# A change to a kernel

A Trainium2 kernel in raw Bass. Each change is traced through the code before it is run; then its result is given, and at the end why.

## The reference

~~~python
import numpy as np
import jax
import jax.numpy as jnp
def _softmax(x, axis=-1):
    return jax.nn.softmax(x, axis=axis)
def _gelu(x):
    return jax.nn.gelu(x, approximate=True)
def _silu(x):
    return jax.nn.silu(x)
def _sigmoid(x):
    return jax.nn.sigmoid(x)
def _layernorm(x, axis=-1, eps=1e-05):
    m = jnp.mean(x, axis=axis, keepdims=True)
    v = jnp.var(x, axis=axis, keepdims=True)
    return (x - m) / jnp.sqrt(v + eps)
def _scatter_add(tgt, idx, src, axis=0):
    return tgt.at[idx].add(src)
def _segment_sum(src, seg, n):
    return jax.ops.segment_sum(src, seg, n)
kernel_name = 'mk_adj_preln_d1_adj_r2_539ac5'
def setup_inputs(seed: int=0):
    np.random.seed(seed)
    _w = jnp.asarray
    def _rec_inputs():
        import jax
        import jax.numpy as jnp
        _gk = jax.random.key(seed)
        x = -0.0002928 + 1 * jax.random.normal(jax.random.fold_in(_gk, 1), (4096, 256), jnp.float32)
        _a = jax.random.bernoulli(jax.random.fold_in(_gk, 2), 0.00390625, (4096, 4096))
        adj = _a.astype(jnp.int32)
        return (x, adj)
    x, adj = _rec_inputs()
    def _L0_gnn_setup():
        import jax, jax.numpy as jnp
        import numpy as np
        N = 4096
        IN_F = 256
        OUT_F = 256
        ALPHA = 0.2
        NEG_INF = -9000000000000000.0
        key = jax.random.key(seed)
        k1, k2, k3, k4, k5 = jax.random.split(key, 5)
        x = jax.random.normal(k1, (N, IN_F), dtype=jnp.float32)
        adj = jax.random.randint(k2, (N, N), 0, 2, dtype=jnp.int32)
        W = jax.random.normal(k3, (OUT_F, IN_F), dtype=jnp.float32) / np.sqrt(IN_F)
        a1 = jax.random.normal(k4, (OUT_F,), dtype=jnp.float32) / np.sqrt(2 * OUT_F)
        a2 = jax.random.normal(k5, (OUT_F,), dtype=jnp.float32) / np.sqrt(2 * OUT_F)
        return {'x': x, 'adj': adj, 'W': W, 'a1': a1, 'a2': a2}
    _L0_gnn_all = _L0_gnn_setup()
    _L0_gnn_in = {k: v for k, v in _L0_gnn_all.items() if k in ('W', 'a1', 'a2')}
    del _L0_gnn_all
    return {'x': x, 'adj': adj, 'L0_gnn_W': _L0_gnn_in['W'], 'L0_gnn_a1': _L0_gnn_in['a1'], 'L0_gnn_a2': _L0_gnn_in['a2']}
def reference(x, adj, L0_gnn_W, L0_gnn_a1, L0_gnn_a2):
    import jax
    import jax.numpy as jnp
    def _L0_gnn_ref(x, adj, W, a1, a2):
        import jax, jax.numpy as jnp
        import numpy as np
        N = 4096
        IN_F = 256
        OUT_F = 256
        ALPHA = 0.2
        NEG_INF = -9000000000000000.0
        h = x @ W.T
        src = h @ a1
        dst = h @ a2
        e = jax.nn.leaky_relu(src[:, None] + dst[None, :], negative_slope=ALPHA)
        e = jnp.where(adj == 0, jnp.float32(NEG_INF), e)
        attention = jax.nn.softmax(e, axis=1)
        h_prime = attention @ h
        return h_prime
    h = jnp.maximum(_layernorm(x, axis=-1), 0.0)
    x = x + _L0_gnn_ref(h, adj, L0_gnn_W, L0_gnn_a1, L0_gnn_a2)
    return x
_drawn_inputs = setup_inputs
def setup_inputs(seed=0):
    import zlib
    import numpy as np
    out = dict(_drawn_inputs(seed))
    spreads = {}
    factors = {'L0_gnn_a1': 4.192}
    for name, (base, spread) in spreads.items():
        noise = np.random.default_rng([zlib.crc32(name.encode()), seed]).standard_normal(out[name].shape)
        drawn = base * np.exp(spread * noise) if base else spread * noise
        out[name] = jnp.asarray(drawn.astype(out[name].dtype))
    for name, factor in factors.items():
        out[name] = (out[name] * factor).astype(out[name].dtype)
    return out
~~~

## The kernel

This version passes the check below. Lines that stand in the diff are not repeated here, as marked.

~~~python
import concourse.bass as bass
from concourse import mybir
from contextlib import ExitStack
def gat_layer(nc, x, adj_t, w, w_t, a1, a2, out):
    fp32, fp16, u32 = mybir.dt.float32, mybir.dt.float16, mybir.dt.uint32
    ALU, ACT, AX = mybir.AluOpType, mybir.ActivationFunctionType, mybir.AxisListType
    P = 128
    N, F = x.shape
    T = N // P
    KC = F // P
# ... lines 11 to 16 stand in the diff
    HALF = RB // 2
    U = 8
    Q = T // U
    R = 4
    AHEAD = 2
    XB = 4
    CT = 512 // P
    CW = CT * P
# ... lines 25 to 33 stand in the diff
            return ctx.enter_context(nc.sbuf_tensor(name, shape, dt))
        def sem(name):
            return ctx.enter_context(nc.semaphore(name))
        x_sb = sb("x_sb", [P, T, F])
        h_sb = sb("h_sb", [P, T, FW])
        v_sb = sb("v_sb", [P, T, 2, F + 2], fp16)
        c_row = sb("c_row", [P, N])
        adj_sb = sb("adj_sb", [P, R, WG], u32)
        p_sb = sb("p_sb", [P, R, WG])
        p_hi = sb("p_hi", [P, R, WG], fp16)
        p_lo = sb("p_lo", [P, R, WG], fp16)
        rows_sb = sb("rows_sb", [P, RB, FD])
        ident = sb("ident", [P, P])
        ones = sb("ones", [P, P])
        w_nat = sb("w_nat", [P, KC, F])
        w_f = sb("w_f", [P, KC, FW])
        w_hi = sb("w_hi", [P, KC, FW], fp16)
# ... lines 51 to 63 stand in the diff
        moments = sb("moments", [P, T, 2])
        eps_sb = sb("eps_sb", [P, 1])
        std = sb("std", [P, T])
        rstd = sb("rstd", [P, T])
        shift = sb("shift", [P, T])
        hn_sb = sb("hn_sb", [P, R, F])
        hnt_hi = sb("hnt_hi", [P, R, F], fp16)
        hnt_lo = sb("hnt_lo", [P, R, F], fp16)
        d_part = sb("d_part", [P, 1])
        d_one = sb("d_one", [1, 1])
# ... lines 74 to 80 stand in the diff
        c_flat = nc.dram_tensor("c_flat", [T, P], fp32, kind="Internal").ap()
        ps = ctx.enter_context(nc.psum_tensor("ps", [P, 8, 512], fp32))
        bank_w, bank_d, bank_s = 0, 1, 2
        bank_t, bank_h = 4, 6
        x_loaded = [sem(f"x_loaded{m}") for m in range(T // XB)]
        w_loaded = sem("w_loaded")
        adj_loaded = [sem(f"adj_loaded{u}") for u in range(R)]
        consts_ready = sem("consts_ready")
        dve_step = sem("dve_step")
# ... lines 90 to 96 stand in the diff
        rstd_ready = sem("rstd_ready")
        std_ready = sem("std_ready")
        shift_ready = sem("shift_ready")
        hn_even_ready = sem("hn_even_ready")
        hn_odd_ready = sem("hn_odd_ready")
        hn_turned = sem("hn_turned")
        hnt_hi_ready = sem("hnt_hi_ready")
        hnt_lo_ready = sem("hnt_lo_ready")
        h_done = sem("h_done")
        h_kept = sem("h_kept")
        d_part_ready = sem("d_part_ready")
        d_turned = sem("d_turned")
        d_one_ready = sem("d_one_ready")
        d_spread = sem("d_spread")
        exp_bias_ready = sem("exp_bias_ready")
        g_ready = sem("g_ready")
        c_exp_ready = sem("c_exp_ready")
        c_col_exp_ready = sem("c_col_exp_ready")
        b_exp_ready = sem("b_exp_ready")
        c_col_ready = sem("c_col_ready")
# ... lines 117 to 123 stand in the diff
        slot_free = sem("slot_free")
        rows_done = sem("rows_done")
        rows_kept = sem("rows_kept")
        den_ready = sem("den_ready")
        inv_den_ready = sem("inv_den_ready")
        out_ready = sem("out_ready")
        last_stored = sem("last_stored")
        rows_free = sem("rows_free")
        c_all_turned = sem("c_all_turned")
        c_turned_kept = sem("c_turned_kept")
        c_flat_stored = sem("c_flat_stored")
        c_row_loaded = sem("c_row_loaded")
        out_stored = [sem(f"out_stored{k}") for k in range(RB)]
        x_v = x.rearrange("(t p) f -> p t f", p=P)
        w_v = w.rearrange("(c p) k -> p c k", p=P)
        w_tv = w_t.rearrange("(c p) o -> p c o", p=P)
        out_v = out.rearrange("(t p) f -> p t f", p=P)
        edges = adj_t.bitcast(u32)
        block = ctx.enter_context(nc.Block())
        @block.sync
        def _(sp):
            sp.dma_start(x_sb[:, 0:XB, :], x_v[:, 0:XB, :]).then_inc(x_loaded[0], 16)
            sp.dma_start(w_nat[:], w_v).then_inc(w_loaded, 16)
            sp.dma_start(w_f[:, :, 0:F], w_tv).then_inc(w_loaded, 16)
            for n, a in enumerate((a1, a2)):
                sp.dma_start(a_sb[:, :, n], a.rearrange("(c p) -> p c", p=P),
                             allow_slow_non_contiguous=True).then_inc(w_loaded, 16)
            for m in range(1, T // XB):
                sp.dma_start(x_sb[:, m * XB:(m + 1) * XB, :], x_v[:, m * XB:(m + 1) * XB, :])\
                  .then_inc(x_loaded[m], 16)
            def load_edges(u, t, g):
                sp.dma_start(adj_sb[:, u % R, :], edges[bass.ds(t * P, P), bass.ds(g * WG, WG)])\
                  .then_inc(adj_loaded[u % R], 16)
            def load_tiles(g, q, first):
                for u in range(U):
                    if u >= R or not first:
                        sp.wait_ge(weights_ready, g * T + q * U + (u - R + 1))
                    load_edges(u, q * U + u, g)
            load_tiles(0, 0, True)
            sp.wait_ge(c_turned_kept, 1)
            sp.dma_start(c_flat, c_turned[:]).then_inc(c_flat_stored, 16)
            sp.wait_ge(c_flat_stored, 16)
            sp.dma_start(c_row[:, WG:N], c_flat.rearrange("t p -> (t p)")[WG:N].partition_broadcast(P))\
              .then_inc(c_row_loaded, 16)
            with sp.Fori(1, Q) as q:
                load_tiles(0, q, False)
            with sp.Fori(1, NG) as g:
                with sp.Fori(0, Q) as q:
                    load_tiles(g, q, False)
            for k in range(RB):
                sp.wait_ge(out_ready, (NG - 1) * RB + k + 1)
                sp.dma_start(out_v[:, (NG - 1) * RB + k, :], rows_sb[:, k, 0:F]).then_inc(last_stored, 16)
            sp.wait_ge(last_stored, 16 * RB)
        @block.gpsimd
        def _(pool):
            nc.gpsimd.memset(ones[:], 1.0).then_inc(consts_ready, 1)
            nc.gpsimd.memset(eps_sb[:], EPS / HN_UP ** 2).then_inc(consts_ready, 1)
            pool.wait_ge(consts_ready, 2)
# ... lines 182 to 187 stand in the diff
                    pool.dma_start(out_v[:, bass.ds(g * RB + k, 1), :], rows_sb[:, k:k + 1, 0:F])\
                        .then_inc(out_stored[k], 16)
                for k in range(RB):
                    pool.wait_ge(out_stored[k], g * 16 + 16)
                    pool.sem_inc(rows_free, 1)
        @block.scalar
        def _(act):
            def std_of(m):
                act.wait_ge(moments_ready, (m + 1) * XB)
                nc.scalar.activation(std[:, m * XB:(m + 1) * XB], moments[:, m * XB:(m + 1) * XB, 1], ACT.Sqrt,
# ... lines 198 to 204 stand in the diff
                    act.wait_ge(hn_turned, t - R + 1)
                nc.scalar.activation(hn_sb[:, t % R, :], x_sb[:, t, :], ACT.Identity, bias=shift[:, t:t + 1],
# ... lines 207 to 216 stand in the diff
                    act.wait_ge(h_done, t - R + 1)
                nc.scalar.activation(hnt_hi[:, t % R, :], ps[:, bank_t + t % 2, 0:F], ACT.Relu).then_inc(hnt_hi_ready, 1)
                if t % 2 == 0 and t + 3 < T:
                    normalise_odd(t + 3)
                if t >= 1:
                    keep_h(t - 1)
                if t % XB == XB - 1 and t // XB + 2 < T // XB:
                    std_of(t // XB + 2)
            keep_h(T - 1)
            act.wait_ge(exp_bias_ready, 1)
# ... lines 227 to 267 stand in the diff
            def link(instruction):
                steps[0] += 1
                instruction.then_inc(dve_step, 1)
                dve.wait_ge(dve_step, steps[0])
            def stats_of(t):
                if t % XB == 0:
                    dve.wait_ge(x_loaded[t // XB], 16)
                nc.vector.bn_stats(stats[:, t, :], x_sb[:, t, :]).then_inc(stats_ready, 1)
            def gather(t):
                dve.wait_ge(stats_ready, t + 1)
                nc.vector.bn_aggr(moments[:, t, :], stats[:, t, :]).then_inc(moments_ready, 1)
            def rstd_of(m):
                dve.wait_ge(std_ready, m + 1)
                batch = slice(m * XB, (m + 1) * XB)
                nc.vector.reciprocal(rstd[:, batch], std[:, batch]).then_inc(rstd_ready, 1)
                dve.wait_ge(rstd_ready, m + 1)
                nc.vector.scalar_tensor_tensor(out=shift[:, batch], in0=moments[:, batch, 0], scalar=-1.0,
                                               in1=rstd[:, batch], op0=ALU.mult, op1=ALU.mult).then_inc(shift_ready, 1)
            def split_hn_lo(t):
                dve.wait_ge(hnt_hi_ready, t + 1)
                nc.vector.scalar_tensor_tensor(out=hnt_lo[:, t % R, :], in0=ps[:, bank_t + t % 2, 0:F], scalar=0.0,
                                               in1=hnt_hi[:, t % R, :], op0=ALU.max, op1=ALU.subtract)\
                    .then_inc(hnt_lo_ready, 1)
            def normalise_even(t):
                if t >= R:
                    dve.wait_ge(hn_turned, t - R + 1)
                nc.vector.tensor_scalar(hn_sb[:, t % R, :], x_sb[:, t, :], moments[:, t, 0:1], rstd[:, t:t + 1],
                                        ALU.subtract, ALU.mult).then_inc(hn_even_ready, 1)
            def moments_of_batch(m):
                for t in range(m * XB, (m + 1) * XB):
                    stats_of(t)
                    if t > m * XB:
                        gather(t - 1)
                gather(t)
# ... lines 302 to 336 stand in the diff
                    split_hn_lo(t - 1)
                if t + 2 * XB < T:
                    gather(t + 2 * XB)
            split_hn_lo(T - 1)
            dve.wait_ge(h_kept, T)
            nc.vector.tensor_reduce(d_part[:], h_sb[:, :, F + 1], AX.X, ALU.max).then_inc(d_part_ready, 1)
            dve.wait_ge(d_turned, 1)
            nc.vector.tensor_reduce(d_one[:], ps[0:1, bank_d, 0:P], AX.X, ALU.max).then_inc(d_one_ready, 1)
            dve.wait_ge(d_spread, 1)
            nc.vector.tensor_scalar(exp_bias[:, 1:2], exp_scale[:, 2:3], ps[:, bank_d, P:P + 1], -1.0, ALU.mult, ALU.mult)
# ... lines 347 to 378 stand in the diff
                nc.vector.tensor_scalar(den[:, bass.ds(g * RB + a, HALF)], rows_sb[:, a:a + HALF, F], den_scale[:, 0:1],
                                        None, ALU.mult).then_inc(den_ready, 1)
                dve.wait_ge(den_ready, g * 2 + (half + 1))
                nc.vector.reciprocal(inv_den[:, bass.ds(g * RB + a, HALF)], den[:, bass.ds(g * RB + a, HALF)])\
                    .then_inc(inv_den_ready, 1)
                dve.wait_ge(inv_den_ready, g * 2 + (half + 1))
            def rows_out(g, k):
                b = g * RB + k
                nc.vector.scalar_tensor_tensor(out=rows_sb[:, k:k + 1, 0:F], in0=rows_sb[:, k:k + 1, 0:F],
                                               scalar=inv_den[:, bass.ds(b, 1)], in1=x_sb[:, bass.ds(b, 1), :],
# ... lines 389 to 403 stand in the diff
                        for k in range(2 * (u - AHEAD - 1), 2 * (u - AHEAD)):
                            rows_out(g - 1, k)
# ... lines 406 to 418 stand in the diff
                link(nc.vector.tensor_scalar(den[:, b:b + 1], ps[:, k, F:FD], den_scale[:, 0:1], None, ALU.mult))
                link(nc.vector.reciprocal(inv_den[:, b:b + 1], den[:, b:b + 1]))
                if k == 0:
                    dve.wait_ge(rows_free, (NG - 1) * RB + RB)
                nc.vector.scalar_tensor_tensor(out=rows_sb[:, k, 0:F], in0=ps[:, k, 0:F], scalar=inv_den[:, b:b + 1],
                                               in1=x_sb[:, b, :], op0=ALU.mult, op1=ALU.add).then_inc(out_ready, 1)
        @block.tensor
        def _(pe):
            pe.sem_inc(slot_free, R)
            pe.wait_ge(w_loaded, 64)
            for c in range(KC):
                for o in range(KC):
                    last = nc.tensor.matmul(ps[:, bank_w, 2 * c:2 * c + 2], w_nat[:, o, c * P:(c + 1) * P], a_sb[:, o, :],
# ... lines 432 to 438 stand in the diff
                if t >= 2:
                    pe.wait_ge(hnt_lo_ready, t - 1)
                for c in range(KC):
                    last = nc.tensor.transpose(ps[:, bank_t + t % 2, c * P:(c + 1) * P],
                                               hn_sb[:, t % R, c * P:(c + 1) * P], ident[:])
                last.then_inc(hn_turned, 1)
            def project(t):
                pe.wait_ge(hnt_hi_ready, t + 1)
                if t >= 2:
                    pe.wait_ge(h_kept, t - 1)
                o = ps[:, bank_h + t % 2, 0:FW]
                for c in range(KC):
                    a = hnt_hi[:, t % R, c * P:(c + 1) * P]
                    nc.tensor.matmul(o, a, w_hi[:, c, :], start=(c == 0), stop=False)
                    nc.tensor.matmul(o, a, w_lo[:, c, :], start=False, stop=False)
                pe.wait_ge(hnt_lo_ready, t + 1)
                for c in range(KC):
                    last = nc.tensor.matmul(o, hnt_lo[:, t % R, c * P:(c + 1) * P], w_hi[:, c, :],
                                            start=False, stop=(c == KC - 1))
                last.then_inc(h_done, 1)
            def spread_s(t):
                o = ps[:, bank_s + t // CT, (t % CT) * P:(t % CT + 1) * P]
                for c in range(KC):
                    hi, lo = (part[:, t % R, c * P:(c + 1) * P] for part in (hnt_hi, hnt_lo))
                    nc.tensor.matmul(o, w1_hi[:, c, :], hi, start=(c == 0), stop=False)
                    nc.tensor.matmul(o, w1_lo[:, c, :], hi, start=False, stop=False)
                    last = nc.tensor.matmul(o, w1_hi[:, c, :], lo, start=False, stop=(c == KC - 1))
                last.then_inc(s_spread, 1)
            pe.wait_ge(consts_ready, 3)
            turn(0)
            pe.wait_ge(w_split, 1)
            for t in range(T):
                if t + 1 < T:
                    turn(t + 1)
                project(t)
                if t < RB:
                    spread_s(t)
            pe.wait_ge(d_part_ready, 1)
            nc.tensor.transpose(ps[0:1, bank_d, 0:P], d_part[:], ident[:]).then_inc(d_turned, 1)
            pe.wait_ge(d_one_ready, 1)
            nc.tensor.matmul(ps[:, bank_d, P:P + 1], ones[0:1, :], d_one[:], start=True, stop=True).then_inc(d_spread, 1)
# ... lines 480 to 490 stand in the diff
                    product(u, t, k, p_hi, 1, False, False)
                pe.wait_ge(p_lo_ready, n + (u + 1))
                for k in range(RB):
                    done = product(u, t, k, p_lo, 0, False, False)
                done.then_inc(slot_free, 1)
            def last_sums(t, n, g):
                pe.wait_ge(p_lo_ready, n + U)
                for k in range(RB):
                    for u in (U - 2, U - 1):
                        product(u, t + u, k, p_hi, 0, False, False)
                        product(u, t + u, k, p_hi, 1, False, False)
                        done = product(u, t + u, k, p_lo, 0, False, u == U - 1)
# ... lines 503 to 517 stand in the diff
                with pe.Fori(1, Q - 1) as q:
# ... lines 519 to 524 stand in the diff
def kernel(x, adj, L0_gnn_W, L0_gnn_a1, L0_gnn_a2):
    import numpy as np
    import concourse.bacc as bacc
    from concourse.bass_utils import run_bass_kernel_spmd as run
    w = np.asarray(L0_gnn_W)
    arrays = {
        "x": np.ascontiguousarray(x),
        "adj_t": np.ascontiguousarray(np.asarray(adj).T),
        "w": np.ascontiguousarray(w),
        "w_t": np.ascontiguousarray(w.T),
        "a1": np.ascontiguousarray(L0_gnn_a1),
        "a2": np.ascontiguousarray(L0_gnn_a2),
    }
    nc = bacc.Bacc("TRN2", target_bir_lowering=False, num_devices=1)
    args = [nc.dram_tensor(name, a.shape, mybir.dt.from_np(a.dtype), kind="ExternalInput").ap()
            for name, a in arrays.items()]
    out = nc.dram_tensor("out", arrays["x"].shape, mybir.dt.float32, kind="ExternalOutput").ap()
    gat_layer(nc, *args, out)
    return run(nc, [arrays], core_ids=[0]).results[0]["out"]
~~~

## The check

Each version is built for the chip and then run in the instruction-level simulator with its race detector on. The run must end, and the outputs must be finite and agree with the reference within bounds. A version can fail by a data race, a semaphore race, a deadlock, NaN or inf, wrong values, a read of memory that it has not written, or a refusal by the build. The simulator fills memory that was never written with NaN and refuses most reads of bytes that still belong to an earlier tile.

## Change 1, to the kernel above

~~~diff
--- before.py
+++ after.py
@@ -11,6 +11,7 @@
     FW = F + 2
     FD = F + 1
     EPS = 1e-5
+    W_PARTS = (slice(0, F), slice(F, FW))
     RB = 8
     NG = T // RB
     WG = RB * P
@@ -25,9 +26,9 @@
     HN_UP = 2.0 ** 11
     W_UP = 2.0 ** 15
     P_UP = 2.0 ** 15
-    V_DOWN = 2.0 ** -15
-    B_UP = 2.0 ** 14
-    DEN_OVER_NUM = B_UP * V_DOWN / (HN_UP * W_UP * V_DOWN * V_DOWN)
+    H_DOWN = 2.0 ** -15
+    ONE_UP = 2.0 ** 14
+    H_UP = HN_UP * W_UP * H_DOWN
     ctx = ExitStack()
     with ctx:
         def sb(name, shape, dt=fp32):
@@ -51,13 +52,14 @@
         w_lo = sb("w_lo", [P, KC, FW], fp16)
         a_sb = sb("a_sb", [P, KC, 2])
         squares = sb("squares", [P, KC, F])
+        squares_a = sb("squares_a", [P, KC, 2])
         sumsq = sb("sumsq", [P, 2])
         norms = sb("norms", [P, 2])
         inv_norms = sb("inv_norms", [P, 2])
         w_scale = sb("w_scale", [P, 2])
         w1_hi = sb("w1_hi", [P, KC, P], fp16)
         w1_lo = sb("w1_lo", [P, KC, P], fp16)
-        exp_scale = sb("exp_scale", [P, 3])
+        exp_scale = sb("exp_scale", [P, 4])
         exp_bias = sb("exp_bias", [P, 2])
         den_scale = sb("den_scale", [P, 1])
         stats = sb("stats", [P, T, nc.vector.BN_STATS_DIM])
@@ -74,7 +76,7 @@
         c_col = sb("c_col", [P, T])
         g_col = sb("g_col", [P, T])
         b_col = sb("b_col", [P, T])
-        bq_col = sb("bq_col", [P, T])
+        p_scale = sb("p_scale", [P, T])
         den = sb("den", [P, T])
         inv_den = sb("inv_den", [P, T])
         c_turned = sb("c_turned", [T, P])
@@ -90,7 +92,12 @@
         wa_done = sem("wa_done")
         sumsq_ready = sem("sumsq_ready")
         sumsq_summed = sem("sumsq_summed")
+        wa_kept = sem("wa_kept")
         norms_ready = sem("norms_ready")
+        w_scale_ready = sem("w_scale_ready")
+        w_hi_ready = sem("w_hi_ready")
+        half_weights_ready = sem("half_weights_ready")
+        half_hi_ready = sem("half_hi_ready")
         w_split = sem("w_split")
         stats_ready = sem("stats_ready")
         moments_ready = sem("moments_ready")
@@ -117,7 +124,9 @@
         s_spread = sem("s_spread")
         b_ready = sem("b_ready")
         v_hi_ready = sem("v_hi_ready")
-        v_lo_ready = sem("v_lo_ready")
+        v_lo_even_ready = sem("v_lo_even_ready")
+        v_lo_odd_ready = sem("v_lo_odd_ready")
+        v_ones_ready = sem("v_ones_ready")
         weights_ready = sem("weights_ready")
         p_hi_ready = sem("p_hi_ready")
         p_lo_ready = sem("p_lo_ready")
@@ -182,6 +191,12 @@
             nc.gpsimd.affine_select(out=ident[:], in_=ones[:], compare_op=ALU.is_equal, fill=0.0,
                                     base=0, pattern=[[-1, P]], channel_multiplier=1).then_inc(consts_ready, 1)
             pool.sem_inc(rows_free, RB)
+            nc.gpsimd.memset(v_sb[:, :, 0, F:FD], ONE_UP).then_inc(v_ones_ready, 1)
+            with pool.Fori(0, T // 2) as i:
+                t = i * 2 + 1
+                pool.wait_ge(v_hi_ready, i * 2 + 2)
+                nc.gpsimd.tensor_tensor(v_sb[:, bass.ds(t, 1), 1, 0:F], h_sb[:, bass.ds(t, 1), 0:F],
+                                        v_sb[:, bass.ds(t, 1), 0, 0:F], ALU.subtract).then_inc(v_lo_odd_ready, 1)
             with pool.Fori(0, NG - 1) as g:
                 for k in range(RB):
                     pool.wait_ge(out_ready, g * RB + (k + 1))
@@ -198,7 +213,8 @@
                                      bias=eps_sb[:, 0:1], scale=HN_UP ** -2).then_inc(std_ready, 1)
             def keep_h(t):
                 act.wait_ge(h_done, t + 1)
-                nc.scalar.activation(h_sb[:, t, :], ps[:, bank_h + t % 2, 0:FW], ACT.Copy).then_inc(h_kept, 1)
+                nc.scalar.activation(h_sb[:, t, :], ps[:, bank_h + t % 2, 0:FW], ACT.Copy, scale=H_DOWN)\
+                    .then_inc(h_kept, 1)
             def normalise_odd(t):
                 act.wait_ge(shift_ready, t // XB + 1)
                 if t >= R:
@@ -207,10 +223,17 @@
                                      scale=rstd[:, t:t + 1]).then_inc(hn_odd_ready, 1)
             act.wait_ge(consts_ready, 2)
             std_of(0)
+            act.wait_ge(w_loaded, 64)
+            nc.scalar.activation(squares[:], w_f[:, :, 0:F], ACT.Square, accum_out=sumsq[:, 0:1]).then_inc(sumsq_ready, 1)
+            act.wait_ge(wa_kept, 1)
+            nc.scalar.activation(squares_a[:], w_f[:, :, F:FW], ACT.Square, accum_out=sumsq[:, 1:2]).then_inc(sumsq_ready, 1)
             act.wait_ge(sumsq_summed, 1)
             nc.scalar.activation(norms[:], ps[:, bank_w, 8:10], ACT.Sqrt).then_inc(norms_ready, 1)
             normalise_odd(1)
             std_of(1)
+            act.wait_ge(w_scale_ready, 1)
+            for n, part in enumerate(W_PARTS):
+                nc.scalar.activation(w_hi[:, :, part], w_f[:, :, part], ACT.Copy, scale=w_scale[:, n:n + 1]).then_inc(w_hi_ready, 1)
             for t in range(T):
                 act.wait_ge(hn_turned, t + 1)
                 if t >= R:
@@ -227,41 +250,52 @@
             for m in range(WG // CW):
                 act.wait_ge(s_spread, (m + 1) * CT)
                 nc.scalar.activation(c_row[:, m * CW:(m + 1) * CW], ps[:, bank_s + m, :], ACT.Exp,
-                                     bias=exp_bias[:, 0:1], scale=exp_scale[:, 0:1]).then_inc(c_exp_ready, 1)
+                                     bias=exp_bias[:, 0:1], scale=exp_scale[:, 3:4]).then_inc(c_exp_ready, 1)
                 if m == 0:
                     nc.scalar.activation(g_col[:], h_sb[:, :, F + 1], ACT.Exp, bias=exp_bias[:, 0:1],
                                          scale=exp_scale[:, 1:2]).then_inc(g_ready, 1)
-            nc.scalar.activation(b_col[:], h_sb[:, :, F + 1], ACT.Exp, bias=exp_bias[:, 1:2],
-                                 scale=exp_scale[:, 2:3]).then_inc(b_exp_ready, 1)
+                    nc.scalar.activation(b_col[:], h_sb[:, :, F + 1], ACT.Exp, bias=exp_bias[:, 1:2],
+                                         scale=exp_scale[:, 2:3]).then_inc(b_exp_ready, 1)
             nc.scalar.activation(c_col[:], h_sb[:, :, F], ACT.Exp, bias=exp_bias[:, 0:1],
                                  scale=exp_scale[:, 0:1]).then_inc(c_col_exp_ready, 1)
             act.wait_ge(c_all_turned, 1)
             nc.scalar.activation(c_turned[:], ps[0:T, bank_w, 0:P], ACT.Copy).then_inc(c_turned_kept, 1)
-            def split_hi(u, n):
+            def split_hi(u, t, n):
                 act.wait_ge(weights_ready, n + (u + 1))
                 act.wait_ge(slot_free, n + (u + 1))
-                nc.scalar.activation(p_hi[:, u % R, :], p_sb[:, u % R, :], ACT.Copy, scale=P_UP)\
+                nc.scalar.activation(p_hi[:, u % R, :], p_sb[:, u % R, :], ACT.Copy, scale=p_scale[:, bass.ds(t, 1)])\
                     .then_inc(p_hi_ready, 1)
+            def split_first_halves():
+                for part, ready, done in ((slice(0, CW), half_weights_ready, half_hi_ready),
+                                          (slice(CW, WG), weights_ready, p_hi_ready)):
+                    act.wait_ge(ready, 1)
+                    nc.scalar.activation(p_hi[:, 0, part], p_sb[:, 0, part], ACT.Copy, scale=p_scale[:, 0:1]).then_inc(done, 1)
             def keep_rows(g):
                 for k in range(RB):
                     act.wait_ge(rows_free, g * RB + (k + 1))
                     act.wait_ge(rows_done, g * RB + (k + 1))
                     nc.scalar.activation(rows_sb[:, k, :], ps[:, k, 0:FD], ACT.Copy).then_inc(rows_kept, 1)
             act.wait_ge(b_ready, 1)
-            with act.Fori(0, Q) as q:
+            def tiles_group0(q, first):
                 for u in range(U):
                     t = q * U + u
-                    nc.scalar.activation(v_sb[:, bass.ds(t, 1), 0, 0:F], h_sb[:, bass.ds(t, 1), 0:F], ACT.Copy,
-                                         scale=bq_col[:, bass.ds(t, 1)]).then_inc(v_hi_ready, 1)
-                    split_hi(u, q * U)
+                    nc.scalar.activation(v_sb[:, bass.ds(t, 1), 0, 0:F], h_sb[:, bass.ds(t, 1), 0:F], ACT.Copy)\
+                        .then_inc(v_hi_ready, 1)
+                    if first and u == 0:
+                        split_first_halves()
+                    else:
+                        split_hi(u, t, q * U)
+            tiles_group0(0, True)
+            with act.Fori(1, Q) as q:
+                tiles_group0(q, False)
             with act.Fori(1, NG) as g:
                 for u in range(U):
                     if u == AHEAD:
                         keep_rows(g - 1)
-                    split_hi(u, g * T)
+                    split_hi(u, u, g * T)
                 with act.Fori(1, Q) as q:
                     for u in range(U):
-                        split_hi(u, g * T + q * U)
+                        split_hi(u, q * U + u, g * T + q * U)
         @block.vector
         def _(dve):
             steps = [0]
@@ -302,35 +336,31 @@
             moments_of_batch(0)
             dve.wait_ge(w_loaded, 64)
             dve.wait_ge(wa_done, 1)
-            nc.vector.tensor_tensor_reduce(out=squares[:], in0=w_f[:, :, 0:F], in1=w_f[:, :, 0:F], scale=1.0, scalar=0.0,
-                                           op0=ALU.mult, op1=ALU.add, accum_out=sumsq[:, 0:1])
-            link(nc.vector.tensor_copy(w_f[:, :, F:FW], ps[:, bank_w, 0:2 * KC].rearrange("p (c n) -> p c n", c=KC)))
-            nc.vector.tensor_tensor_reduce(out=squares[:, :, 0:2], in0=w_f[:, :, F:FW], in1=w_f[:, :, F:FW], scale=1.0,
-                                           scalar=0.0, op0=ALU.mult, op1=ALU.add,
-                                           accum_out=sumsq[:, 1:2]).then_inc(sumsq_ready, 1)
+            nc.vector.tensor_copy(w_f[:, :, F:FW], ps[:, bank_w, 0:2 * KC].rearrange("p (c n) -> p c n", c=KC))\
+                .then_inc(wa_kept, 1)
+            rstd_of(0)
+            normalise_even(0)
+            normalise_even(2)
             dve.wait_ge(norms_ready, 1)
             link(nc.vector.tensor_scalar(norms[:], norms[:], 1e-15, None, ALU.max))
             link(nc.vector.reciprocal(inv_norms[:], norms[:]))
-            link(nc.vector.tensor_scalar(w_scale[:], inv_norms[:], W_UP, None, ALU.mult))
-            for n, factor in enumerate((-0.8, 0.8, 0.2)):
-                nc.vector.tensor_scalar(exp_scale[:, n:n + 1], norms[:, 1:2], factor / (HN_UP * W_UP), None, ALU.mult)
-            link(nc.vector.tensor_scalar(den_scale[:], inv_norms[:, 0:1], 1.0 / 8.0, None, ALU.mult))
-            for n, (a, b) in enumerate(((0, F), (F, FW))):
-                link(nc.vector.tensor_scalar(w_hi[:, :, a:b], w_f[:, :, a:b], w_scale[:, n:n + 1], None, ALU.mult))
-                last = nc.vector.scalar_tensor_tensor(out=w_lo[:, :, a:b], in0=w_f[:, :, a:b], scalar=w_scale[:, n:n + 1],
-                                                      in1=w_hi[:, :, a:b], op0=ALU.mult, op1=ALU.subtract)
+            nc.vector.tensor_scalar(w_scale[:], inv_norms[:], W_UP, None, ALU.mult).then_inc(w_scale_ready, 1)
+            for n, factor in enumerate((-0.8, 0.8, 0.2, -0.8 * H_DOWN)):
+                nc.vector.tensor_scalar(exp_scale[:, n:n + 1], norms[:, 1:2], factor / H_UP, None, ALU.mult)
+            link(nc.vector.tensor_scalar(den_scale[:], inv_norms[:, 0:1], H_UP / ONE_UP, None, ALU.mult))
+            for n, part in enumerate(W_PARTS):
+                dve.wait_ge(w_hi_ready, n + 1)
+                last = nc.vector.scalar_tensor_tensor(out=w_lo[:, :, part], in0=w_f[:, :, part], scalar=w_scale[:, n:n + 1],
+                                                      in1=w_hi[:, :, part], op0=ALU.mult, op1=ALU.subtract)
             link(last)
             nc.vector.tensor_copy(w1_hi[:], w_hi[:, :, F:F + 1].to_broadcast([P, KC, P]))
             nc.vector.tensor_copy(w1_lo[:], w_lo[:, :, F:F + 1].to_broadcast([P, KC, P])).then_inc(w_split, 1)
             moments_of_batch(1)
-            rstd_of(0)
-            normalise_even(0)
-            normalise_even(2)
             for t in range(T):
-                if t % XB == 0 and t + XB < T:
+                if t % XB == XB - 2 and t + 2 < T:
                     rstd_of(t // XB + 1)
-                if t % 2 == 1 and t + 3 < T:
-                    normalise_even(t + 3)
+                if t % 2 == 0 and 2 <= t < T - 2:
+                    normalise_even(t + 2)
                 if t + 2 * XB < T:
                     stats_of(t + 2 * XB)
                 if t >= 1:
@@ -347,32 +377,35 @@
             nc.vector.tensor_scalar(exp_bias[:, 0:1], exp_scale[:, 0:1], ps[:, bank_d, P:P + 1], None, ALU.mult)\
                 .then_inc(exp_bias_ready, 1)
             for m in range(WG // CW):
+                part = slice(m * CW, (m + 1) * CW)
                 dve.wait_ge(c_exp_ready, m + 1)
-                first = c_row[:, m * CW:(m + 1) * CW]
-                link(nc.vector.tensor_scalar(first, first, 1.0, None, ALU.min))
-            dve.wait_ge(b_exp_ready, 1)
-            nc.vector.tensor_scalar(bq_col[:], b_col[:], V_DOWN, None, ALU.mult).then_inc(b_ready, 1)
-            link(nc.vector.tensor_scalar(v_sb[:, :, 0, F], b_col[:], B_UP, None, ALU.mult))
-            link(nc.vector.scalar_tensor_tensor(out=v_sb[:, :, 1, F], in0=b_col[:], scalar=B_UP, in1=v_sb[:, :, 0, F],
-                                                op0=ALU.mult, op1=ALU.subtract))
+                link(nc.vector.tensor_scalar(c_row[:, part], c_row[:, part], 1.0, None, ALU.min))
+                if m == 0:
+                    dve.wait_ge(g_ready, 1)
+                    dve.wait_ge(adj_loaded[0], 16)
+                nc.vector.scalar_tensor_tensor(out=p_sb[:, 0, part], in0=c_row[:, part], scalar=g_col[:, 0:1],
+                                               in1=adj_sb[:, 0, part], op0=ALU.max, op1=ALU.min)\
+                    .then_inc(weights_ready if m else half_weights_ready, 1)
+                if m == 0:
+                    dve.wait_ge(b_exp_ready, 1)
+                    nc.vector.tensor_scalar(p_scale[:], b_col[:], P_UP, None, ALU.mult).then_inc(b_ready, 1)
+            dve.wait_ge(b_ready, 1)
             dve.wait_ge(c_col_exp_ready, 1)
             nc.vector.tensor_scalar(c_col[:], c_col[:], 1.0, None, ALU.min).then_inc(c_col_ready, 1)
-            dve.wait_ge(g_ready, 1)
             def edge_weights(u, t, loads, g):
                 dve.wait_ge(adj_loaded[u % R], loads)
                 nc.vector.scalar_tensor_tensor(out=p_sb[:, u % R, :], in0=c_row[:, bass.ds(g * WG, WG)],
                                                scalar=g_col[:, bass.ds(t, 1)], in1=adj_sb[:, u % R, :],
                                                op0=ALU.max, op1=ALU.min).then_inc(weights_ready, 1)
-            def split_lo(u, n):
+            def split_lo(u, t, n):
                 dve.wait_ge(p_hi_ready, n + (u + 1))
-                nc.vector.scalar_tensor_tensor(out=p_lo[:, u % R, :], in0=p_sb[:, u % R, :], scalar=P_UP,
+                nc.vector.scalar_tensor_tensor(out=p_lo[:, u % R, :], in0=p_sb[:, u % R, :], scalar=p_scale[:, bass.ds(t, 1)],
                                                in1=p_hi[:, u % R, :], op0=ALU.mult, op1=ALU.subtract)\
                     .then_inc(p_lo_ready, 1)
-            def values_lo(t):
+            def values_lo_even(t):
                 dve.wait_ge(v_hi_ready, t + 1)
-                nc.vector.scalar_tensor_tensor(out=v_sb[:, bass.ds(t, 1), 1, 0:F], in0=h_sb[:, bass.ds(t, 1), 0:F],
-                                               scalar=bq_col[:, bass.ds(t, 1)], in1=v_sb[:, bass.ds(t, 1), 0, 0:F],
-                                               op0=ALU.mult, op1=ALU.subtract).then_inc(v_lo_ready, 1)
+                nc.vector.tensor_tensor(v_sb[:, bass.ds(t, 1), 1, 0:F], h_sb[:, bass.ds(t, 1), 0:F],
+                                        v_sb[:, bass.ds(t, 1), 0, 0:F], ALU.subtract).then_inc(v_lo_even_ready, 1)
             def inverses(g, half):
                 a = half * HALF
                 dve.wait_ge(rows_kept, g * RB + (a + HALF))
@@ -389,15 +422,17 @@
                                                op0=ALU.mult, op1=ALU.add).then_inc(out_ready, 1)
             def tiles_group0(q, first):
                 for u in range(U):
-                    edge_weights(u, q * U + u, q * 32 + 16 * (u // R + 1), 0)
-                    values_lo(q * U + u)
                     if u > 0 or not first:
-                        split_lo(u - 1, q * U)
+                        edge_weights(u, q * U + u, q * 32 + 16 * (u // R + 1), 0)
+                    if u % 2 == 0:
+                        values_lo_even(q * U + u)
+                    if u > 0 or not first:
+                        split_lo(u - 1, q * U + (u - 1), q * U)
             def tiles(g, q, first):
                 for u in range(U):
                     edge_weights(u, q * U + u, g * (32 * Q) + q * 32 + 16 * (u // R + 1), g)
                     if u > 0 or not first:
-                        split_lo(u - 1, g * T + q * U)
+                        split_lo(u - 1, q * U + (u - 1), g * T + q * U)
                     if first and AHEAD < u <= AHEAD + RB // 2:
                         if (u - AHEAD - 1) % 2 == 0:
                             inverses(g - 1, (u - AHEAD - 1) // 2)
@@ -406,13 +441,13 @@
             tiles_group0(0, True)
             with dve.Fori(1, Q) as q:
                 tiles_group0(q, False)
-            split_lo(U - 1, T - U)
+            split_lo(U - 1, T - 1, T - U)
             dve.wait_ge(c_row_loaded, 16)
             with dve.Fori(1, NG) as g:
                 tiles(g, 0, True)
                 with dve.Fori(1, Q) as q:
                     tiles(g, q, False)
-                split_lo(U - 1, g * T + (T - U))
+                split_lo(U - 1, T - 1, g * T + (T - U))
             for k in range(RB):
                 b = (NG - 1) * RB + k
                 dve.wait_ge(rows_done, b + 1)
@@ -432,7 +467,7 @@
                                             start=(o == 0), stop=(o == KC - 1))
             last.then_inc(wa_done, 1)
             pe.wait_ge(consts_ready, 1)
-            pe.wait_ge(sumsq_ready, 1)
+            pe.wait_ge(sumsq_ready, 2)
             nc.tensor.matmul(ps[:, bank_w, 8:10], ones[:], sumsq[:], start=True, stop=True).then_inc(sumsq_summed, 1)
             def turn(t):
                 pe.wait_ge(hn_odd_ready if t % 2 else hn_even_ready, t // 2 + 1)
@@ -480,11 +515,18 @@
             pe.wait_ge(c_col_ready, 1)
             nc.tensor.transpose(ps[0:T, bank_w, 0:P], c_col[:], ident[:]).then_inc(c_all_turned, 1)
             def product(u, t, k, part, v, start, stop):
-                return nc.tensor.matmul(ps[:, k, 0:FD], part[:, u % R, k * P:(k + 1) * P], v_sb[:, bass.ds(t, 1), v, 0:FD],
+                width = F if v else FD
+                return nc.tensor.matmul(ps[:, k, 0:width], part[:, u % R, k * P:(k + 1) * P],
+                                        v_sb[:, bass.ds(t, 1), v, 0:width],
                                         start=start, stop=stop, skip_group_check=True)
             def sums(u, t, n, g, first):
-                pe.wait_ge(p_hi_ready, n + (u + 1))
+                if first and g is None:
+                    pe.wait_ge(half_hi_ready, 1)
+                else:
+                    pe.wait_ge(p_hi_ready, n + (u + 1))
                 for k in range(RB):
+                    if first and g is None and k == CT:
+                        pe.wait_ge(p_hi_ready, 1)
                     if first and g is not None:
                         pe.wait_ge(rows_kept, (g - 1) * RB + (k + 1))
                     product(u, t, k, p_hi, 0, first, False)
@@ -503,15 +545,18 @@
                     done.then_inc(rows_done, 1)
                 pe.wait_ge(rows_done, (g + 1) * RB)
                 pe.sem_inc(slot_free, 2)
+            def values_ready(q, u):
+                pe.wait_ge(v_lo_odd_ready if u % 2 else v_lo_even_ready, q * (U // 2) + (u // 2 + 1))
             def tiles(g, q, first, last):
                 n = q * U if g is None else g * T + q * U
                 for u in range(U - 2 if last else U):
                     if g is None:
-                        pe.wait_ge(v_lo_ready, q * U + (u + 1))
+                        values_ready(q, u)
                     sums(u, q * U + u, n, g, first and u == 0)
                 if last:
                     if g is None:
-                        pe.wait_ge(v_lo_ready, T)
+                        values_ready(q, U - 2)
+                        values_ready(q, U - 1)
                     last_sums(q * U, n, 0 if g is None else g)
             def group(g):
                 tiles(g, 0, True, False)
@@ -519,6 +564,7 @@
                     tiles(g, q, False, False)
                 tiles(g, Q - 1, False, True)
             pe.wait_ge(c_turned_kept, 1)
+            pe.wait_ge(v_ones_ready, 1)
             group(None)
             with pe.Fori(1, NG) as g:
                 group(g)
~~~

### Trace

1. The diff, hunk by hunk.
 - Constants: `W_PARTS` is added. `V_DOWN`, `B_UP` and `DEN_OVER_NUM` give way to `H_DOWN`, `ONE_UP` and `H_UP` = 2^11·2^15·2^-15 = 2^11.
 - Buffers: `squares_a` is new, `exp_scale` grows to 4 columns, `bq_col` becomes `p_scale`.
 - Semaphores: `wa_kept`, `w_scale_ready`, `w_hi_ready`, `half_weights_ready`, `half_hi_ready`, `v_lo_even_ready`, `v_lo_odd_ready` and `v_ones_ready`.
 - Pool: memset of the `v_sb` ones column and a loop for the odd tiles' low values.
 - ACT: `keep_h` scales by `H_DOWN`; the sums of squares and the `w_hi` split move here; `b_col` exp moves into m == 0; `split_hi` scales by `p_scale`; tile 0 is split in halves.
 - DVE: the prologue is reordered around `wa_kept`, `rstd_of(0)`, `w_hi_ready` and `moments_of_batch(1)`; tile 0's edge weights are made in halves; `values_lo` covers even tiles only.
 - PE: waits for `sumsq_ready` 2, narrows the v=1 product to F, waits for the halves, and waits for values by parity.

2. Sizes: N=4096, T=32, F=256, KC=2, RB=8, NG=4, WG=1024, CW=512, XB=4, Q=4, R=4. The new SBUF bytes are a few dozen per partition, so space does not grow materially.

3. Sums of squares. Is `w_f[:, :, 0:F]` loaded before ACT squares it? Four DMAs post 16 each on `w_loaded`, and ACT waits for 64. DVE's copy into columns F:FW touches other bytes than the first Square reads. The second Square follows `act.wait_ge(wa_kept, 1)`, which rides on that copy. `sumsq_ready` gets two increments from ACT, and `pe.wait_ge(sumsq_ready, 2)` needs both. PE's write to bank 0 columns 8:10 therefore follows DVE's read of columns 0:4 in that bank, through `wa_kept`. An ACTIVATE can give an accumulator output, as the Trainium skill states on its ScalarE page, so the operand form is not a concern.

4. First part of the prologue on both queues. DVE runs `moments_of_batch(0)`: four `gather` calls, so `moments_ready` reaches 4. ACT's `std_of(0)` needs (0+1)·4 = 4, passes, and raises `std_ready` to 1. DVE copies to `w_f`, raises `wa_kept`, and runs `rstd_of(0)` (needs `std_ready` 1), which gives `shift_ready` 1. Then `normalise_even(0)` and `normalise_even(2)` run with t < R and no wait. Then `dve.wait_ge(norms_ready, 1)`. ACT meanwhile passes `sumsq_summed` and posts `norms_ready` 1. `normalise_odd(1)` needs `shift_ready` ≥ 1//4+1 = 1, which is met. So this stretch advances.

5. Next part on both queues; do the two engines' waits form a cycle? ACT's printed order is `normalise_odd(1)`, `std_of(1)`, then `act.wait_ge(w_scale_ready, 1)`, then the two `w_hi` activations that raise `w_hi_ready`. `std_of(1)` begins with `act.wait_ge(moments_ready, (m + 1) * XB)`, that is 8.
 DVE's order is: `norms` max, reciprocal, `w_scale` (raises `w_scale_ready`), four `exp_scale` columns, `den_scale`, then for n = 0 `dve.wait_ge(w_hi_ready, n + 1)`, that is 1. Only after both `w_lo` parts, `w1_hi` and `w1_lo` comes `moments_of_batch(1)`, which would carry `moments_ready` from 4 to 8.

6. Does another line raise `moments_ready`? Its increments are in `gather`, called from `moments_of_batch` and from the t loop (`gather(t + 2 * XB)`); both remaining callers lie after the `w_hi_ready` wait on the same queue. The lines from the end of `moments_of_batch` into the prologue are printed without a gap, so no extra batch hides there. Could `w_hi_ready` be raised elsewhere? The printed increment is only the ACT loop over `W_PARTS`, below `std_of(1)`. Both engines take their streams in order: the Trainium skill's TensorE page gives ACT and DVE as strict FIFO, with reordering only on PE, so nothing steps past a blocked wait.
 Values at the stop: `moments_ready` = 4, ACT needs 8; `w_hi_ready` = 0, DVE needs 1. ACT cannot reach its `w_hi` lines, DVE cannot reach batch 1. In the old code the same `std_of(1)` was harmless, since DVE made `w_hi` itself and depended on ACT only for `norms_ready`, posted before that call.

7. Consequences elsewhere. PE completes `turn(0)` at best and stops at `pe.wait_ge(w_split, 1)`, raised by `w1_lo`. SP fills the four adjacency slots of the first trip and then waits for `weights_ready`. Pool waits at `v_hi_ready` 2. No engine breaks the cycle.

8. Is anything refused or raced before the stop? `ACT.Copy` with a per-partition `scale` operand was used already with `bq_col`. `w_scale` is read by ACT after `w_scale_ready`. The pool memset writes fp16 16384, representable, in column F only, away from the columns 0:F of the others. `hn_sb` slots 0, 2 and 1 are distinct. No earlier conflict appears in the printed lines.

9. The rest, briefly. Scaling: `h_sb` now carries `H_UP`, and `exp_scale` columns 0 to 2 divide by it. Column 3 is -0.8·2^-15/2^11 = -0.8/2^26, matching the unscaled PSUM in `spread_s`. `den_scale` stays inv_norm/8, since `H_UP / ONE_UP` = 2^-3. `p_scale` is at most 2^15 because b ≤ 1, and fp16 holds that.

10. Halves of tile 0. m = 0 posts `half_weights_ready`, m = 1 posts `weights_ready` 1. ACT posts `half_hi_ready`, then `p_hi_ready` 1. PE uses columns 0:512 for k = 0..3 and waits for `p_hi_ready` at k = CT = 4. The counts for tile 0 agree with `split_lo(0, ...)`. Parity waits: tile 5 needs `v_lo_odd_ready` 3, the third odd tile; tile 30 needs `v_lo_even_ready` 16. These agree, and none is reached.

11. Weighing. The numeric rescaling and the half-tile handshake hold. The prologue does not: the wait for `moments_ready` 8 sits ahead of ACT's `w_hi` work, while DVE's batch-1 moments sit behind its wait for that work. It holds on every schedule and comes before any later suspicion could matter. The expected result is a deadlock.

Verdict before the run: it deadlocks (chance of passing: 2 in 100).

### Result

The version deadlocked.

~~~text
DeadlockException: Deadlock detected!
simulate(): machine quiescent with 25 timeline(s) still parked — deadlock:
  core 0 I-1140: parked on SemWait { wait: SyncWait { sync_type: semaphore, id: 121, ant_name: Some("w_hi_ready"), wait_mode: sem_ge_imm, wait_value: Some(1), wait_reg: None }, receive_overhead_ns: 7 }
  core 0 I-2004: parked on SemWait { wait: SyncWait { sync_type: semaphore, id: 124, ant_name: Some("w_split"), wait_mode: sem_ge_imm, wait_value: Some(1), wait_reg: None }, receive_overhead_ns: 12 }
  core 0 I-4114: parked on SemWait { wait: SyncWait { sync_type: semaphore, id: 149, ant_name: Some("v_hi_ready"), wait_mode: sem_ge_reg, wait_value: None, wait_reg: Some("Pool_tmp_335") }, receive_overhead_ns: 8 }
[cut]
~~~

## Trying a fix

Steps 5 and 6 found it: the cut message parks I-1140 on `w_hi_ready` 1 and I-2004 on `w_split`. A repair must raise `w_hi_ready` before ACT waits for `moments_ready` 8; moving `std_of(1)` below the `w_hi` loop keeps DVE's new order.

~~~diff
--- before.py
+++ after.py
@@ -231,8 +231,8 @@
             nc.scalar.activation(norms[:], ps[:, bank_w, 8:10], ACT.Sqrt).then_inc(norms_ready, 1)
             normalise_odd(1)
-            std_of(1)
             act.wait_ge(w_scale_ready, 1)
             for n, part in enumerate(W_PARTS):
                 nc.scalar.activation(w_hi[:, :, part], w_f[:, :, part], ACT.Copy, scale=w_scale[:, n:n + 1]).then_inc(w_hi_ready, 1)
+            std_of(1)
             for t in range(T):
                 act.wait_ge(hn_turned, t + 1)
~~~

ACT now needs only `w_scale_ready` before both `w_hi` increments, so DVE reaches `moments_of_batch(1)` and brings `moments_ready` to 8 for `std_of(1)`. `std_ready` 2 still precedes ACT's t loop, while DVE first needs it in `rstd_of(1)` at t = 2. No count or buffer changes. The remaining risk is a second fault in the half-tile start, Pool's odd values or the rescaling, none of which the failed run reached; the printed waits there agree. Chance of passing: 90 in 100.

The patched version passed the check.

The run confirms that the cycle is gone and that no other fault shows; it did not go to a chip. The patch cures the fault and gives up only `std_of(1)`'s place before the wait. "A repair must raise `w_hi_ready`" first is too strong: moving `moments_of_batch(1)` above DVE's wait on it would also break the cycle (not run). "None of which the failed run reached" is false for the rescaling: `exp_scale` and `den_scale` precede that wait.

## Why change 1 failed

The deciding rule comes from the code, together with the Trainium skill's TensorE page: ACT and DVE queues are strict FIFO, so neither passes its own blocked wait. In the passing kernel `std_of(1)` stood at the same place, but DVE made `w_hi` itself; before batch 1 it needed from ACT only `norms_ready`, posted earlier. A chip would hang too (not run), since neither of the two waits can ever be met.

The trace in hindsight. The verdict of deadlock was right, by the real cause, and steps 5 and 6, which decided it, hold. Step 2's "few dozen" new bytes per partition are 20 by the declared shapes (16 for `squares_a`, 4 for the fourth column of `exp_scale`), which leaves its conclusion unchanged. Step 7's stops of PE and Pool are borne out by the parked waits; SP's wait, ACT's wait on `moments_ready` and the value of Pool's wait are not in the printed part; the code gives them. Step 6 uses only printed callers of `gather`. The trace named no second fault. The patched version keeps the rescaling and the tile 0 halves that steps 9 and 10 cleared, and its run supports them in the simulator. That says nothing about the chip.

To carry over. When work moves from one in-order engine to another, list every wait already ahead of its new place, and check that no such wait depends on work that the old engine has queued behind its new wait for the moved result.
